# A change to a kernel

A Trainium2 kernel in raw Bass. Each change is traced through the code before it is run; then its result is given, and at the end why.

## The inputs

From the reference program:

~~~python
kernel_name = 'mk_sandwich_d1_jaxref_r8_afa092'
_drawn_inputs = setup_inputs
def setup_inputs(seed: int=0):
    np.random.seed(seed)
    _w = jnp.asarray
    def _L0_attn_setup():
        import jax, jax.numpy as jnp
        import numpy as np
        B, S, E, H = (4, 512, 128, 16)
        D = E // H
        def _phi(x):
            return jax.nn.elu(x) + 1.0
        key = jax.random.key(seed)
        k1, k2, k3 = jax.random.split(key, 3)
        x = jax.random.normal(k1, (B, S, E), dtype=jnp.float32)
        W_qkv = jax.random.normal(k2, (E, 3 * E), dtype=jnp.float32) * E ** (-0.5)
        b_qkv = jnp.zeros((3 * E,), dtype=jnp.float32)
        W_proj = jax.random.normal(k3, (E, E), dtype=jnp.float32) * E ** (-0.5)
        b_proj = jnp.zeros((E,), dtype=jnp.float32)
        return {'x': x, 'W_qkv': W_qkv, 'b_qkv': b_qkv, 'W_proj': W_proj, 'b_proj': b_proj}
    _L0_attn_in = _L0_attn_setup()
    def _L0_ffn_setup():
        import jax, jax.numpy as jnp
        import numpy as np
        EPS = 1e-05
        LN_EPS = 1e-05
        NUM_EXPERTS = 8
        TOP_K = 2
        HIDDEN = 128
        INTER = 256
        def _swiglu(x, wg, wu, wd):
            return jax.nn.silu(x @ wg) * (x @ wu) @ wd
        key = jax.random.key(seed)
        ks = jax.random.split(key, 10)
        B, S, H, I, E = (8, 512, HIDDEN, INTER, NUM_EXPERTS)
        std_h = 1.0 / np.sqrt(H)
        std_i = 1.0 / np.sqrt(I)
        return {'x': jax.random.normal(ks[0], (B, S, H), dtype=jnp.float32), 'ln_scale': jnp.ones((H,), dtype=jnp.float32), 'ln_bias': jnp.zeros((H,), dtype=jnp.float32), 'gate_w': jax.random.normal(ks[1], (E, H), dtype=jnp.float32) * 0.01, 'Wg': jax.random.normal(ks[2], (E, H, I), dtype=jnp.float32) * std_h, 'Wu': jax.random.normal(ks[3], (E, H, I), dtype=jnp.float32) * std_h, 'Wd': jax.random.normal(ks[4], (E, I, H), dtype=jnp.float32) * std_i, 'sWg': jax.random.normal(ks[5], (H, I), dtype=jnp.float32) * std_h, 'sWu': jax.random.normal(ks[6], (H, I), dtype=jnp.float32) * std_h, 'sWd': jax.random.normal(ks[7], (I, H), dtype=jnp.float32) * std_i}
    _L0_ffn_in = _L0_ffn_setup()
    _d = {'L0_attn_x': _L0_attn_in['x'], 'L0_attn_W_qkv': _L0_attn_in['W_qkv'], 'L0_attn_b_qkv': _L0_attn_in['b_qkv'], 'L0_attn_W_proj': _L0_attn_in['W_proj'], 'L0_attn_b_proj': _L0_attn_in['b_proj'], 'L0_ffn_ln_scale': _L0_ffn_in['ln_scale'], 'L0_ffn_ln_bias': _L0_ffn_in['ln_bias'], 'L0_ffn_gate_w': _L0_ffn_in['gate_w'], 'L0_ffn_Wg': _L0_ffn_in['Wg'], 'L0_ffn_Wu': _L0_ffn_in['Wu'], 'L0_ffn_Wd': _L0_ffn_in['Wd'], 'L0_ffn_sWg': _L0_ffn_in['sWg'], 'L0_ffn_sWu': _L0_ffn_in['sWu'], 'L0_ffn_sWd': _L0_ffn_in['sWd']}
    _x0 = _d['L0_attn_x']
    _d['L0_attn_x'] = jax.random.normal(jax.random.fold_in(jax.random.key(seed), 1), (8, 1024, 128), dtype=_x0.dtype)
    del _x0
    return _d
def setup_inputs(seed=0):
    import zlib
    import numpy as np
    out = dict(_drawn_inputs(seed))
    spreads = {'L0_attn_b_qkv': (0.0, 0.1),
     'L0_attn_b_proj': (0.0, 0.1),
     'L0_ffn_ln_scale': (1.0, 0.2),
     'L0_ffn_ln_bias': (0.0, 0.1)}
    factors = {}
    for name, (base, spread) in spreads.items():
        noise = np.random.default_rng([zlib.crc32(name.encode()), seed]).standard_normal(out[name].shape)
        drawn = base * np.exp(spread * noise) if base else spread * noise
        out[name] = jnp.asarray(drawn.astype(out[name].dtype))
    for name, factor in factors.items():
        out[name] = (out[name] * factor).astype(out[name].dtype)
    return out
~~~

## The kernel

This version passes the check below. Parts that the changes do not touch are left out, as marked.

~~~python
import concourse.bass as bass
from concourse import mybir
from contextlib import ExitStack
P = 128
E = 128
B, S = 8, 1024
NT = S // P
HEADS, D = 16, 8
INTER = 256
IC = INTER // P
NE = 8
TOK = B * S
W = 2 * P
CAP = TOK + W
ROW = E + 16
UNITS = 2 * TOK // W + NE
SLOTS = NE * CAP + NE * W
PADS = 2 * (NE * W + NE * W)
TILES = 2
WSLOTS = 4
XDEEP = 4
SLOTS_C = 4
LANES = 4
C_ADD_AT = (9, 14)
C_GROUPS = ((0, 1, 8), (1, 2, 8), (3, 2, 8), (5, 2, 6), (7, 1, 4))
C_HELD = 2
QU = 8
GROUPS = UNITS // QU
HALF = QU // 2
HALVES = UNITS // HALF
YB = 4
FIRST = 5
N1 = 32
N2 = UNITS - N1
J1 = N1 // QU
SEG = 2 * NE
FIRST_DONE = 48
LN_EPS = 1e-5
EPS = 1e-5
SHIFT = 17
THIRD = 0.375
X_STATS_AT = (16, 17, 18, 19, 21, 22, 24, 25)
PHI_AT = (15, 17, 20, 23, 25, 26, 29)
WEIGHTS_AT = (17, 19, 22, 23, 24, 25, 27)
ROUTER_AT = tuple(range(44, 61))
PRODUCTS_AT = (40, 47, 58, 66)
SLOTS_AT = (61, 62, 63, 64)
RANK_AT = 4
FIRST_XNORM = 4
STAGES = 7
LATE = 2
STRAND = 6
SPLIT_STEP = 41
SEVENTH = B - 2
RANKS_OF = {5: SEVENTH, 21: B - 1}
T_AT = (14, 16)
LOGITS_AT = 18
COUNT_AT = 24
X_AHEAD = 3
SLOTS7_FROM = 5
MAIN_FROM = 5
ROUTER_FROM = 18
WEIGHTS_FROM = 21
SLOTS_FROM = 22
TABLE_FROM = 24
U_AFTER = 12
UT_AFTER = (14, 16)
EXP_AFTER = {4: SEVENTH, 20: B - 1}
SCATTER_AFTER = (4, 16)
PADS_AFTER = 27
TABLE1_AT = tuple(range(1, 36, 2))
C_LOAD_AT = (55, 57, 59, 61, 63)
C_FROM = 58
C_STRAND = 3
C_NORM_AFTER = (66, 67)
PACK_AT = 5
XNT_AT = 6
Q_AT = 6
XN_TILES = {1: range(0, 4), 2: range(4, 6), 4: range(6, 8)}
EXP_AT = 5
KEEP = 2 * NT * E + NT
def program(nc, x, w_qkv, b_qkv, w_proj, b_proj, ln_scale, ln_bias, gate_w, wg, wu, wd, swg, swu, swd, out):
    f32, f32r, bf16, i32 = mybir.dt.float32, mybir.dt.float32r, mybir.dt.bfloat16, mybir.dt.int32
    ALU, ACT, AX = mybir.AluOpType, mybir.ActivationFunctionType, mybir.AxisListType
    ds = bass.ds
    x_v = x.rearrange("b (p t) f -> b p (t f)", t=NT)
    out_v = out.rearrange("b (p t) f -> b p (t f)", t=NT)
    wgu_dram = nc.dram_tensor("wgu_dram", (NE, P, 2 * INTER), f32, kind="Internal").ap()
    slots_dram = nc.dram_tensor("slots_dram", (SLOTS, ROW), f32, kind="Internal").ap()
    routed_dram = nc.dram_tensor("routed_dram", (2 * TOK + PADS, E), f32, kind="Internal").ap()
    routed_v = routed_dram[0:2 * TOK, :].rearrange("(b p t) f -> b p (t f)", b=B, p=P)
    ctx = ExitStack()
    with ctx:
        def sb(name, shape, dt=f32):
            return ctx.enter_context(nc.sbuf_tensor(name, shape, dt))
        def pb(name):
            return ctx.enter_context(nc.psum_tensor(name, [P, 512], f32))
        def sem(name):
            return ctx.enter_context(nc.semaphore(name))
        wqkv = sb("wqkv", [P, 3 * E])
        wgu = [sb("wgu_slots", [P, NE, 2 * INTER]), sb("pair_rows", [P, NE, 2 * INTER])]
        wdn = sb("wdn", [P, NE, IC * E])
        swgu = sb("swgu", [P, 2 * INTER])
        swdn = sb("swdn", [P, IC * E])
        ident = sb("ident", [P, P])
        ones = sb("ones", [P, P])
        ones_bf = sb("ones_bf", [P, 512], bf16)
        tri = sb("tri", [P, P], bf16)
        head_mask = sb("head_mask", [P, HEADS])
        bias3 = sb("bias3", [P, 3 * E])
        bias_bf = sb("bias_bf", [P, 3 * E], bf16)
        bias_part = sb("bias_part", [P, 3 * E], bf16)
        bias_acc = sb("bias_acc", [P, 3 * E])
        gate_t = sb("gate_t", [P, NE])
        gate_s = sb("gate_s", [P, NE])
        gate_c = sb("gate_c", [P, NE])
        gate_b = sb("gate_b", [P, NE])
        ln_sc = sb("ln_sc", [P, 1])
        ln_bi = sb("ln_bi", [P, 1])
        ln_bi_w = sb("ln_bi_w", [P, P])
        minus1 = sb("minus1", [P, 1])
        warm = sb("warm", [P, 1])
        rank_of = sb("rank_of", [P, NE])
        region = sb("region", [P, NE])
        tok2 = sb("tok2", [P, B * NT])
        powers = sb("powers", [P, QU])
        lower8 = sb("lower8", [P, NE, NE])
        unit_no = sb("unit_no", [P, UNITS])
        pad_rows = sb("pad_rows", [P, TILES * NE, ROW])
        keep = sb("keep", [P, B, KEEP])
        gu_stage = keep[:, B - 2:B, 0:NE // 2 * 2 * INTER]
        u_rows_ = sb("u_rows", [P, 2, NT, ROW])
        u_row = [u_rows_[:, i, :, :] for i in range(2)]
        slot_i = [sb(f"slot_i{i}", [P, 2 * NT], i32) for i in range(2)]
        spare_rows = keep[:, 4:6, :].rearrange("p b n -> p (b n)")[:, 0:TILES * NE * ROW].rearrange("p (e n) -> p e n", n=ROW)
        xn = sb("xn", [P, NT, ROW])
        xnT = sb("xnT", [P, S])
        q_e = sb("q_e", [P, 2, 512])
        k_e = sb("k_e", [P, 2, 2, E])
        pqT = sb("pqT", [P, S])
        pk = sb("pk", [P, NT, E])
        v1 = sb("v1", [P, NT, ROW])
        kvm = sb("kvm", [P, E + HEADS])
        att = sb("att", [P, NT, E])
        eps_z = sb("eps_z", [1, 2, HEADS])
        zr = sb("zr", [P, 2, 2, HEADS])
        nb_r = [sb(f"nb_r{i}", [P, 2 * NT]) for i in range(2)]
        uT = sb("uT", [P, S])
        st_a = sb("st_a", [P, NT, 6])
        st_r = [sb(f"st_r{i}", [P, 2 * NT, 6]) for i in range(2)]
        sum_a, gap_a, mean_a = (sb(f"{i}_a", [P, NT]) for i in ("sum", "gap", "mean"))
        sum_r, gap_r, mean_r, var_r = (sb(f"{i}_r", [P, 2 * NT]) for i in ("sum", "gap", "mean", "var"))
        ve_a, nt_a, r_a = (sb(f"{i}_a", [P, NT]) for i in ("ve", "nt", "r"))
        ve_r, nt_r = sb("ve_r", [P, 3 * NT]), sb("nt_r", [P, 3 * NT])
        r_r = [sb(f"r_r{i}", [P, 3 * NT]) for i in range(2)]
        r_4 = sb("r_4", [P, NT])
        ve = sb("ve", [P, 2 * NT])
        nt_ = sb("nt_", [P, 2 * NT])
        lg = sb("lg", [P, NT, NE])
        lg2 = sb("lg2", [P, NT, NE])
        cand = sb("cand", [P, NT, NE])
        oh1 = sb("oh1", [P, NT, NE])
        oh2 = sb("oh2", [P, NT, NE])
        oh_bf = sb("oh_bf", [P, NT, NE], bf16)
        total = sb("total", [P, NE])
        total_new = sb("total_new", [P, NE])
        total_bf = sb("total_bf", [P, NE], bf16)
        m1 = sb("m1", [P, NT])
        m2 = sb("m2", [P, NT])
        i2 = sb("i2", [P, NT])
        r_in = sb("r_in", [P, NT, NE + 1])
        r_exp = sb("r_exp", [P, NT, NE + 1])
        esum = sb("esum", [P, NT])
        den = sb("den", [P, NT])
        pos = sb("pos", [P, NT, NE])
        slot_f = sb("slot_f", [P, 2 * NT])
        act_s = sb("act_s", [P, 2, 512])
        hid_s = sb("hid_s", [P, 2, 2, 512])
        act_g = [act_s[:, 0, :], act_s[:, 1, :], q_e[:, 0, :], q_e[:, 1, :]]
        hid = hid_s[:, :, :, :].rearrange("p a c n -> p (a c) n")
        xb = [xn, v1]
        yb = [pk, pqT[:, :].rearrange("p (t n) -> p t n", n=E),
              wgu[0][:, WSLOTS:WSLOTS + 2, :].rearrange("p e n -> p (e n)").rearrange("p (t n) -> p t n", n=E), att]
        xbT = sb("xbT", [P, XDEEP, W])
        yi = sb("yi", [P, 2 * YB, NT], i32)
        other = sb("other", [P, 2 * YB, NT])
        yw = sb("yw", [P, 2 * YB, NT])
        cnt = sb("cnt", [P, NE])
        tl_i = sb("tl_i", [P, SEG], i32)
        tl_s = sb("tl_s", [P, SEG], i32)
        tl = sb("tl", [P, SEG])
        tl8 = sb("tl8", [P, NE, NE])
        cum = sb("cum", [P, NE])
        gain = sb("gain", [P, NE])
        through = sb("through", [P, 1 + NE])
        expert_key = sb("expert_key", [P, NE])
        lower16 = sb("lower16", [P, SEG, SEG])
        len16 = sb("len16", [P, SEG])
        tl16 = sb("tl16", [P, SEG, SEG])
        cum17 = sb("cum17", [P, 1 + SEG])
        base17 = sb("base17", [P, 1 + SEG])
        key17 = sb("key17", [P, 1 + SEG])
        gain16 = sb("gain16", [P, SEG])
        first_row = sb("first_row", [P, N2])
        past = sb("past", [P, N2 * SEG])
        pk_sum = sb("pk_sum", [P, UNITS])
# ... lines 207 to 234 left out
        setup = sem("setup")
        setup_ps = sem("setup_ps")
        attn_ps, xnT_ps, q_ps, kv_ps, sum_ps = sem("attn_ps"), sem("xnT_ps"), sem("q_ps"), sem("kv_ps"), sem("sum_ps")
        uT_ps, logit_ps, rank_ps = sem("uT_ps"), sem("logit_ps"), sem("rank_ps")
        gate_ps, up_ps, y_ps, xbT_ps = sem("gate_ps"), sem("up_ps"), sem("y_ps"), sem("xbT_ps")
# ... lines 240 to 268 left out
        def of(b, n, k=0):
            return b * n + k
        def is_int(b):
            return isinstance(b, int)
        def w_unit(i):
            return wgu[0][:, i % WSLOTS, :]
        def pair(b):
            places = [wgu[1][:, i * NE // 2:(i + 1) * NE // 2, :].rearrange("p e n -> p (e n)") for i in range(2)]
            places += [pad_rows[:, :, :].rearrange("p e n -> p (e n)")[:, 0:2 * NT * E], u_rows_[:, :, :, :].rearrange("p a t n -> p (a t n)")[:, 0:2 * NT * E]]
            return places[b % SLOTS_C].rearrange("p (t c n) -> p t c n", c=2, n=E)
        def late(b):
            return is_int(b) and b >= B - LATE
        def uT_at(b):
            return xnT if is_int(b) and b == B - 1 else uT
        def kept(b, a, z):
            return keep[:, ds(b, 1), a:z].rearrange("p b n -> p (b n)")
        def schedule(step):
            for s in range(B):
                step(s, s % 2)
        def u_bank(k, i):
            return bank_t[1 if is_int(k) and k == B - 1 else 1 - i]
        def x_bank(n):
            return bank_t[0 if n < N1 else n % 2]
        def y_bank(n):
            return bank_h[n % 2]
        def has(b):
            return not is_int(b) or 0 <= b < B
        block = ctx.enter_context(nc.Block())
        @block.sync
        def _(sp):
            def load_x(b):
                if b >= 2:
                    sp.wait_ge(x_loaded[b % 2], 16 * (b // 2))
                sp.dma_start(kept(b, 0, NT * E), x_v[b, :, :]).then_inc(x_loaded[b % 2], 16)
            load_x(0)
            sp.dma_start(wqkv[:, :], w_qkv).then_inc(w_loaded, 16)
            for i in range(3):
                sp.dma_start(bias3[i:i + 1, :], b_qkv.rearrange("(a n) -> a n", a=1)).then_inc(w_loaded, 16)
            sp.dma_start(gate_t[:, :], gate_w.rearrange("e f -> f e"), allow_slow_non_contiguous=True).then_inc(w_loaded, 16)
            sp.dma_start(ln_sc[:, :], ln_scale.rearrange("(f a) -> f a", a=1)).then_inc(w_loaded, 16)
            sp.dma_start(ln_bi[:, :], ln_bias.rearrange("(f a) -> f a", a=1)).then_inc(w_loaded, 16)
# ... lines 310 to 334 left out
            def load_weights(n):
                e = sp.value_load(unit_ei[0:1, n:n + 1], min_val=0, max_val=NE - 1)
                sp.dma_start(w_unit(n), wgu_dram[ds(e, 1), :, :].rearrange("e p n -> p (e n)")).then_inc(w_in[n % WSLOTS], 16)
            def load_unit(n):
                i = n % QU
                row = sp.value_load(unit_row[0:1, n:n + 1], min_val=0, max_val=SLOTS - W)
                sp.dma_start(xb[i // HALF][:, TILES * (i % HALF):TILES * (i % HALF) + TILES, :],
                             slots_dram[ds(row, W), :].rearrange("(p t) n -> p t n", t=TILES)).then_inc(xb_in[i], 16)
            def load_pads():
                sp.wait_ge(pads_ready, 1)
                for e in range(NE):
                    row = sp.value_load(pad_i[0:1, e:e + 1], min_val=0, max_val=NE * CAP - W)
                    sp.dma_start(slots_dram[ds(row, W), :].rearrange("(p t) n -> p (t n)", t=TILES),
                                 pad_rows[:, TILES * e:TILES * e + TILES, :].rearrange("p t n -> p (t n)")).then_inc(pads_in, 16)
            def load_pair(b):
                if b >= SLOTS_C:
                    sp.wait_ge(pair_read, b - SLOTS_C + 1)
                sp.dma_start(pair(b).rearrange("p t c n -> p (t c n)"), routed_v[b, :, :]).then_inc(pair_in[b % SLOTS_C], 16)
            def store(b):
                sp.wait_ge(res_ready, b + 1)
                sp.dma_start(out_v[b, :, :], kept(b, 0, NT * E)).then_inc(stored, 16)
            sp.wait_ge(table_ready, 1)
            sp.wait_ge(w_out, 32)
            for n in range(WSLOTS):
                load_weights(n)
            for lane in lane_out:
                sp.wait_ge(lane, 16 * (2 * NT // LANES) * FIRST)
            sp.wait_ge(xnT_ps, 2 * B)
            for n in range(HALF):
                load_unit(n)
            sp.wait_ge(sum_ps, B)
            for n in range(HALF, QU):
                load_unit(n)
            for n in range(UNITS - WSLOTS):
                sp.wait_ge(up_ps, n + 1)
                if n + WSLOTS == N1:
                    sp.wait_ge(table_ready, 2)
                load_weights(n + WSLOTS)
                if n == PADS_AFTER:
                    load_pads()
                if n % HALF == 0:
                    sp.wait_ge(yi_sb, n // HALF + 1)
                if n + QU < N1 or N1 <= n < UNITS - QU:
                    load_unit(n + QU)
                if n == N1 - 1:
                    sp.wait_ge(pads_in, 16 * NE)
                    for lane in lane_out:
                        sp.wait_ge(lane, 16 * (2 * NT // LANES) * B)
                    for i in range(QU):
                        load_unit(N1 + i)
                if n == C_LOAD_AT[0]:
                    for place in y_out:
                        for done in place:
                            sp.wait_ge(done, 16 * HALF * (FIRST_DONE // HALF // YB))
                if n in C_LOAD_AT:
                    load_pair(C_LOAD_AT.index(n))
            for place in range(YB):
                for done in y_out[place]:
                    sp.wait_ge(done, 16 * HALF * len(range(place, HALVES, YB)))
            for b in range(FIRST, B):
                load_pair(b)
            for b in range(B):
                store(b)
            sp.wait_ge(stored, 16 * B)
        @block.gpsimd
        def _(pool):
            g = nc.gpsimd
            n = [0]
            def link(ins):
                n[0] += 1
                ins.then_inc(setup, 1)
            link(g.memset(ident[:, :], 0.0))
            link(g.memset(ones[:, :], 1.0))
            link(g.memset(ones_bf[:, :], 1.0))
            link(g.memset(tri[:, :], 1.0))
            link(g.memset(head_mask[:, :], 1.0))
            link(g.memset(eps_z[:, :, :], 1e-6))
            link(g.memset(lower8[:, :, :], 1.0))
            link(g.memset(lower16[:, :, :], 1.0))
            link(g.memset(through[:, 0:1], 0.0))
            link(g.memset(cum17[:, 0:1], 0.0))
            link(g.memset(base17[:, SEG:SEG + 1], float(NE * ((1 << SHIFT) + CAP))))
            for i in range(2):
                link(g.memset(u_row[i][:, :, E + 4:ROW], 0.0))
            link(g.memset(v1[:, :, E:E + 1], 1.0))
            link(g.memset(total[:, :], 0.0))
            link(g.memset(total_bf[:, :], 0.0))
            link(g.iota(rank_of[:, :], [[-1, NE]], base=NE, channel_multiplier=0, allow_small_or_imprecise_dtypes=True))
            for e in range(NE):
                link(g.memset(region[:, e:e + 1], float(e * CAP)))
            for e in range(NE):
                link(g.memset(expert_key[:, e:e + 1], float(e * ((1 << SHIFT) + CAP))))
            link(g.iota(first_row[:, :], [[W, N2]], base=0, channel_multiplier=0, allow_small_or_imprecise_dtypes=True))
            for i in range(QU):
                link(g.memset(powers[:, i:i + 1], float(NE ** i)))
            link(g.memset(unit_e[:, 0:2], 0.0))
            link(g.iota(tok2[:, :].rearrange("p (b t) -> p b t", b=B), [[2 * S, B], [2, NT]], base=0, channel_multiplier=2 * NT, allow_small_or_imprecise_dtypes=True))
            link(g.iota(unit_no[:, :], [[1, UNITS]], base=0, channel_multiplier=0, allow_small_or_imprecise_dtypes=True))
            pool.wait_ge(setup, n[0])
            link(g.affine_select(out=ident[:, :], in_=ident[:, :], compare_op=ALU.not_equal, fill=1.0, base=0, pattern=[[-1, P]], channel_multiplier=1))
            link(g.affine_select(out=tri[:, :], in_=tri[:, :], compare_op=ALU.is_gt, fill=0.0, base=0, pattern=[[1, P]], channel_multiplier=-1))
            link(g.affine_select(out=lower8[:, :, :], in_=lower8[:, :, :], compare_op=ALU.is_ge, fill=0.0, base=0, pattern=[[1, NE], [-1, NE]], channel_multiplier=0))
            link(g.affine_select(out=lower16[:, :, :], in_=lower16[:, :, :], compare_op=ALU.is_ge, fill=0.0, base=0, pattern=[[1, SEG], [-1, SEG]], channel_multiplier=0))
            link(g.affine_select(out=head_mask[:, :], in_=head_mask[:, :], compare_op=ALU.is_ge, fill=0.0, base=0, pattern=[[-D, HEADS]], channel_multiplier=1))
            pool.wait_ge(setup, n[0])
            g.affine_select(out=head_mask[:, :], in_=head_mask[:, :], compare_op=ALU.is_ge, fill=0.0, base=D - 1, pattern=[[D, HEADS]], channel_multiplier=-1).then_inc(consts, 1)
            link(g.memset(spare_rows, 0.0))
            link(g.memset(pad_rows[:, :, :], 0.0))
            pool.wait_ge(setup, n[0])
            link(g.iota(spare_rows[:, :, E:E + 1], [[2, TILES * NE], [0, 1]], base=2 * TOK + 2 * NE * W, channel_multiplier=2 * TILES * NE, allow_small_or_imprecise_dtypes=True))
            link(g.iota(pad_rows[:, :, E:E + 1], [[2 * P, TILES * NE], [0, 1]], base=2 * TOK, channel_multiplier=2, allow_small_or_imprecise_dtypes=True))
            pool.wait_ge(setup, n[0])
            pool.sem_inc(spares, 1)
            pool.wait_ge(ew_loaded, 16 * (4 + NE))
            def scatter(k, par):
                pool.wait_ge(slots_ready, k + 1)
                for i in range(2 * NT):
                    t, c = divmod(i, 2)
                    at = k * 2 * NT + i
                    if i % (LANES if k < FIRST else 2 * NT) == 0 and at:
                        for lane in lane_out:
                            pool.wait_ge(lane, 16 * (at // LANES))
                    g.indirect_dma_start(slots_dram, bass.IndirectOffsetOnAxis(ap=slot_i[par][:, c * NT + t:c * NT + t + 1], axis=0),
                                         u_row[par][:, t, :], None).then_inc(lane_out[i % LANES], 16)
            def scatter_y(n):
                h, k = n // HALF, n % HALF
                if k == 0:
                    pool.wait_ge(yi_sb, h + 1)
                for t in range(TILES):
                    pool.wait_ge(y_sb, TILES * n + t + 1)
                    at = TILES * k + t
                    g.indirect_dma_start(routed_dram, bass.IndirectOffsetOnAxis(ap=yi[:, h % (2 * YB), at:at + 1], axis=0), yb[h % YB][:, at, :], None).then_inc(y_out[h % YB][t], 16)
            for k in range(SEVENTH):
                scatter(k, k % 2)
            for n in range(SCATTER_AFTER[0]):
                scatter_y(n)
            scatter(SEVENTH, SEVENTH % 2)
            for n in range(*SCATTER_AFTER):
                scatter_y(n)
            scatter(B - 1, (B - 1) % 2)
            for n in range(SCATTER_AFTER[1], UNITS):
                scatter_y(n)
        @block.tensor
        def _(pe):
            mm = nc.tensor.matmul
            pe.wait_ge(consts, 1)
            def gate_sums():
                pe.wait_ge(setup_ps, 1)
                mm(bank_h[0][:, 0:NE], ones[:, :], gate_s[:, :], start=True, stop=True)
                mm(bank_h[0][:, NE:2 * NE], ln_bi_w[:, :], gate_t[:, :], start=True, stop=True).then_inc(setup_ps, 1)
            def attn(k, uses):
                pe.wait_ge(kvm_sb, of(k, 1, 1))
                pe.wait_ge(pq_sb, of(k, 2, 2))
                for i in uses:
                    if i < 2:
                        pe.wait_ge(pk_sb, of(k, 4, 4))
                    else:
                        pe.wait_ge(att_sb, of(k, 4, i - 1))
                    for h in range(2):
                        t = 2 * i + h
                        mm(bank_p[i % 2][:, 256 * h:256 * h + E + HEADS], pqT[:, t * P:(t + 1) * P], kvm[:, :], start=h == 0, stop=False)
                    sums = bank_p[i % 2][:, :].rearrange("p (h n) -> p h n", h=2)[:, :, E:E + HEADS]
                    mm(sums, ones[0:1, :], eps_z[0:1, :, :], start=False, stop=True).then_inc(attn_ps, 1)
            def transpose_xn(f):
                pe.wait_ge(xn_act, of(f, 1, 1))
                for i in range(2):
                    if has(f - 2):
                        if i == 0:
                            pe.wait_ge(uT_sb, of(f, 2, -2))
                        else:
                            pe.wait_ge(rank_read, f - 1)
                    elif has(f - 1):
                        if i == 0:
                            pe.wait_ge(kvm_sb, f)
                        else:
                            pe.wait_ge(xnT_sb, 2 * f)
                    for t in range(4 * i, 4 * i + 4):
                        last = nc.tensor.transpose(bank_t[i][:, (t % 4) * P:(t % 4 + 1) * P], xn[:, t, 0:E], ident[:, :])
                    last.then_inc(xnT_ps, 1)
            def queries(f):
                for i in range(2):
                    pe.wait_ge(xnT_sb, of(f, 2, i + 1))
                    if not is_int(f) or f > 0:
                        pe.wait_ge(att_sb, of(f, 4, i - 1))
                    mm(bank_p[i][:, :], bias_bf[:, 0:E], ones_bf[:, :], start=True, stop=False)
                    mm(bank_p[i][:, :], wqkv[:, 0:E], xnT[:, i * 512:(i + 1) * 512], start=False, stop=True).then_inc(q_ps, 1)
            def keys_values(f):
                for i in range(4):
                    if i < 2:
                        pe.wait_ge(pq_sb, of(f, 2, i + 1))
                    else:
                        pe.wait_ge(pk_sb, of(f, 4, i - 1))
                    for h in range(2):
                        t = 2 * i + h
                        o = bank_p[i % 2][:, 256 * h:256 * h + 256]
                        mm(o, ones_bf[:, 0:P], bias_bf[:, E:3 * E], start=True, stop=False)
                        last = mm(o, xnT[:, t * P:(t + 1) * P], wqkv[:, E:3 * E], start=False, stop=True)
                    last.then_inc(kv_ps, 1)
                for t in range(NT):
                    if t % 2 == 0:
                        pe.wait_ge(pk_sb, of(f, 4, t // 2 + 1))
                    last = mm(bank_t[0][:, 0:E + 1], pk[:, t, :], v1[:, t, 0:E + 1], start=t == 0, stop=t == NT - 1)
                last.then_inc(sum_ps, 1)
            def shared(m, par, stage):
                half = 1 if stage in (3, 5, 6) else 0
                H = m * 2 + half
                k = par * 2 + half
                first = is_int(m) and m == 0 and half == 0
                def gate_up(c, which):
                    bank = ring[(k + 2 * c + which) % 4]
                    last = mm(bank[:, :], swgu[:, which * INTER + c * P:which * INTER + (c + 1) * P], uT_at(m)[:, half * 512:(half + 1) * 512], start=True, stop=True)
                    last.then_inc(sup_ps if which else sgate_ps, 1)
                if stage in (0, 3):
                    pe.wait_ge(uT_sb, of(m, 2, half + 1))
                    if half:
                        pe.wait_ge(shid_sb, of(m, 4, 1))
                    gate_up(0, 0)
                if stage in (1, 3):
                    if half:
                        pe.wait_ge(ssilu, of(m, 4, 2))
                    gate_up(0, 1)
                if stage in (2, 5):
                    gate_up(1, 0)
                    if not first:
                        pe.wait_ge(sy_sb, of(m, 2, half))
                    gate_up(1, 1)
                if stage in (4, 6):
                    pe.wait_ge(shid_sb, of(m, 4, 2 * half + 2))
                    for t in range(4):
                        for c in range(IC):
                            last = mm(ring[k % 4][:, t * P:(t + 1) * P], hid_s[:, half, c, t * P:(t + 1) * P], swdn[:, c * E:(c + 1) * E], start=c == 0, stop=c == IC - 1)
                    last.then_inc(sy_ps, 1)
            def transpose_u(k, par, uses):
                for i in uses:
                    pe.wait_ge(u_act if i else u_dve, of(k, 1, 1))
                    if i == 1 and has(k + 1):
                        pe.wait_ge(kvm_sb, of(k, 1, 2))
                    if i == 1 and k == B - 1:
                        pe.wait_ge(uT_sb, 2 * k + 1)
                    for t in range(4 * i, 4 * i + 4):
                        last = nc.tensor.transpose(u_bank(k, i)[:, (t % 4) * P:(t % 4 + 1) * P], u_row[par][:, t, 0:E], ident[:, :])
                    last.then_inc(uT_ps, 1)
            def logits(k):
                for t in range(NT):
                    if t % 4 == 0:
                        pe.wait_ge(uT_sb, of(k, 2, t // 4 + 1))
                    last = mm(bank_t[1][:, t * NE:(t + 1) * NE], uT_at(k)[:, t * P:(t + 1) * P], gate_c[:, :], start=True, stop=True)
                last.then_inc(logit_ps, 1)
            def ranks(m):
                pe.wait_ge(oh_ready, of(m, 1, 1))
                o = bank_t[1]
                if m == FIRST:
                    mm(o[:, 128:128 + NE], ones_bf[:, 0:P], total_bf[:, :], start=True, stop=True)
                oh = oh_bf[:, :, :].rearrange("p t e -> p (t e)")
                mm(o[:, 64:128], tri[:, :], oh, start=True, stop=False)
                for s in range(1, NT):
                    mm(o[:, 64 + s * NE:128], ones_bf[:, 0:P], oh[:, 0:(NT - s) * NE], start=False, stop=False)
                mm(o[:, 64:128], ones_bf[:, 0:P], total_bf[:, :].unsqueeze(1).to_broadcast([P, NT, NE]), start=False, stop=True).then_inc(rank_ps, 1)
            def step(s, par):
                m = s - 1
# ... lines 595 to 615 left out
            def late_stages():
                for i in range(LATE * STAGES):
                    shared(B - LATE + i // STAGES, (B - LATE + i // STAGES) % 2, i % STAGES)
            def last_batch(n):
                m = B - 1
                if n in T_AT:
                    transpose_u(m, m % 2, [T_AT.index(n)])
                if n == LOGITS_AT:
                    pe.wait_ge(uT_sb, 2 * B)
                    logits(m)
                if n in RANKS_OF:
                    ranks(RANKS_OF[n])
                if n == COUNT_AT:
                    pe.wait_ge(oh_ready, B + 1)
                    mm(bank_t[1][:, 128:128 + NE], ones_bf[:, 0:P], total_bf[:, :], start=True, stop=True).then_inc(cnt_ps, 1)
            transpose_xn(0)
            gate_sums()
# ... lines 633 to 639 left out
            def load_pack(j):
                pe.reg_load(pack_reg, unit_pack[0:1, ds(j, 1)])
            def group_experts():
                at = {i: 3 * (i if i >= 0 else QU + 2 + i) for i in range(-2, QU)}
                number = pe.snap(pack_reg, min_val=0, max_val=(1 << 3 * (QU + 2)) - 1)
                return {i: ((number >> at[i]) & (NE - 1)).with_bounds(min_val=0, max_val=NE - 1) for i in at}
            def transpose_x(x_bank_, i, j):
                k = i % QU
                pe.wait_ge(xb_in[k], (j + i // QU) * 16 + 16)
                for t in range(TILES):
                    last = nc.tensor.transpose(x_bank_[:, t * P:(t + 1) * P], xb[k // HALF][:, TILES * (k % HALF) + t, 0:E], ident[:, :])
                last.then_inc(xbT_ps, 1)
            def gate_up(j, n_, i, first):
                pe.wait_ge(w_in[i % WSLOTS], j * (16 * QU // WSLOTS) + 16 * (i // WSLOTS) + 16)
                for bank, which, done, read in ((bank_g, 0, gate_ps, silu), (bank_p, 1, up_ps, hid_sb)):
                    if not first or i >= 2:
                        pe.wait_ge(read, n_ - 1)
                    for c in range(IC):
                        last = mm(bank[i % 2][:, c * W:(c + 1) * W], w_unit(i)[:, which * INTER + c * P:which * INTER + (c + 1) * P], xbT[:, i % XDEEP, :], start=True, stop=True)
                    last.then_inc(done, 1)
            def down(n_, i, e, first):
                if not first:
                    pe.wait_ge(y_sb, TILES * n_ - TILES)
                bank = bank_h[i % 2]
                for t in range(TILES):
                    for c in range(IC):
                        last = mm(bank[:, t * E:(t + 1) * E], hid[:, i % XDEEP, c * W + t * P:c * W + (t + 1) * P],
                                  wdn[:, ds(e, 1), c * E:(c + 1) * E].rearrange("p e n -> p (e n)"), start=c == 0, stop=c == IC - 1)
                last.then_inc(y_ps, 1)
# ... lines 669 to 684 left out
            def drain(j, e):
                for i in (QU - 2, QU - 1):
                    n_ = j * QU + i
                    pe.wait_ge(hid_sb, n_ + 1)
                    down(n_, i, e[i], False)
            load_pack(0)
            pe.wait_ge(sy_sb, 2 * (B - LATE))
# ... lines 692 to 697 left out
            for j in range(J1):
                e = group(j, True, j == 0, j == J1 - 1)
            drain(J1 - 1, e)
            pe.wait_ge(silu, N1)
# ... lines 702 to 709 left out
            pe.wait_ge(sy_sb, 2 * B)
            group(J1, False, True, False)
            with pe.Fori(J1 + 1, GROUPS - 1) as j:
                group(j, False, False, False)
            e = group(GROUPS - 1, False, False, True)
            drain(GROUPS - 1, e)
        @block.scalar
        def _(act):
            A = nc.scalar.activation
            def xnT_of(f):
                for i in range(2):
                    act.wait_ge(xnT_ps, of(f, 2, i + 1))
                    A(xnT[:, i * 512:(i + 1) * 512], bank_t[i][:, :], ACT.Copy).then_inc(xnT_sb, 1)
            def exps(f):
                for i in range(2):
                    act.wait_ge(q_ps, of(f, 2, i + 1))
                    A(q_e[:, i, :], bank_p[i][:, :], ACT.Exp, bias=minus1[:, 0:1]).then_inc(q_exp, 1)
                for i in range(4):
                    act.wait_ge(kv_ps, of(f, 4, i + 1))
                    o = bank_p[i % 2][:, :].rearrange("p (h n) -> p h n", h=2)
                    A(v1[:, 2 * i:2 * i + 2, 0:E], o[:, :, E:2 * E], ACT.Copy)
                    A(k_e[:, i % 2, :, :], o[:, :, 0:E], ACT.Exp, bias=minus1[:, 0:1]).then_inc(kv_exp, 1)
            def silu_of(n):
                act.wait_ge(gate_ps, n + 1)
                A(act_g[n % XDEEP], bank_g[n % 2][:, :], ACT.Silu).then_inc(silu, 1)
            def u_of(k, par):
                act.wait_ge(norm_done, of(k, 1, 3))
                for t in range(NT // 2, NT):
                    ins = A(u_row[par][:, t, 0:E], kept(k, t * E, (t + 1) * E), ACT.Identity, bias=nb_r[par][:, t:t + 1], scale=r_r[par][:, NT + t:NT + t + 1])
                ins.then_inc(u_act, 1)
            def xn_of(f, par, tiles):
                act.wait_ge(norm_done, of(f, 1, 1))
                for t in tiles:
                    ins = A(xn[:, t, 0:E], kept(f, t * E, (t + 1) * E), ACT.Identity, bias=nb_r[par][:, NT + t:NT + t + 1], scale=r_r[par][:, 2 * NT + t:2 * NT + t + 1])
                if t == NT - 1:
                    ins.then_inc(xn_act, 1)
            def router_exp(m):
                act.wait_ge(r_ready, of(m, 1, 1))
                A(r_exp[:, :, :], r_in[:, :, :], ACT.Exp).then_inc(r_done, 1)
            def uT_of(k, i):
                if i:
                    A(u_row[k % 2][:, :, E], tok2[:, k * NT:(k + 1) * NT], ACT.Copy)
                act.wait_ge(uT_ps, of(k, 2, i + 1))
                A(uT_at(k)[:, i * 512:(i + 1) * 512], u_bank(k, i)[:, :], ACT.Copy).then_inc(uT_sb, 1)
# ... lines 754 to 784 left out
            def late_stages():
                for i in range(LATE * STAGES):
                    shared(B - LATE + i // STAGES, (B - LATE + i // STAGES) % 2, i % STAGES)
            def last_batch(n):
                m = B - 1
                if n == U_AFTER:
                    u_of(m, m % 2)
                if n in UT_AFTER:
                    uT_of(m, UT_AFTER.index(n))
                if n in EXP_AFTER:
                    router_exp(EXP_AFTER[n])
# ... lines 796 to 802 left out
            def x_of(n):
                act.wait_ge(xbT_ps, n + 1)
                A(xbT[:, n % XDEEP, :], x_bank(n)[:, 0:W], ACT.Copy).then_inc(xbT_sb, 1)
            def y_of(n):
                h, k = n // HALF, n % HALF
                act.wait_ge(y_ps, n + 1)
                if k == 0:
# ... lines 810 to 812 left out
                    else:
                        act.wait_ge((sum_ps, attn_ps, setup_ps, x1_done)[h], (B, 4 * B, 3, B)[h])
                for t in range(TILES):
                    at = TILES * k + t
                    A(yb[h % YB][:, at, :], y_bank(n)[:, t * E:(t + 1) * E], ACT.Copy, scale=yw[:, h % (2 * YB), at:at + 1]).then_inc(y_sb, 1)
            def c_norm(g):
                first, batches, act_tiles = C_GROUPS[g]
                act.wait_ge(rc_ready, g + 1)
                for h in range(batches):
                    for t in range(act_tiles):
                        y = kept(first + h, (NT + t) * E, (NT + t + 1) * E)
                        at = slice(h * NT + t, h * NT + t + 1)
                        ins = A(y, y, ACT.Identity, bias=shift[:, g % 2, at], scale=r_c[:, g % 2, at])
                        if t == act_tiles - 1:
                            ins.then_inc(y_normed, 1)
                        yield
# ... lines 829 to 853 left out
                    pass
        @block.vector
        def _(dv):
            v = nc.vector
            base, n = [0], [0]
            def inc(ins):
                n[0] += 1
                ins.then_inc(dve, 1)
                return n[0]
            def wait(k=None):
                dv.wait_ge(dve, base[0] + (n[0] if k is None else k))
            def link(ins):
                inc(ins)
                wait()
            def rsqrt(dst, var, t):
                k = inc(v.tensor_scalar(dst.bitcast(i32), var.bitcast(i32), -0.5, float(0x5f3759df), ALU.mult, ALU.add))
                yield
                wait(k)
                k = inc(v.tensor_tensor(t, dst, dst, ALU.mult))
                yield
                wait(k)
                k = inc(v.tensor_tensor(t, t, var, ALU.mult))
                yield
                wait(k)
                k = inc(v.scalar_tensor_tensor(out=t, in0=t, scalar=-10.0 / 3.0, in1=t, op0=ALU.add, op1=ALU.mult))
                yield
                wait(k)
                k = inc(v.scalar_tensor_tensor(out=dst, in0=t, scalar=5.0, in1=dst, op0=ALU.add, op1=ALU.mult))
                yield
                wait(k)
                k = inc(v.tensor_tensor(t, dst, dst, ALU.mult))
                yield
                wait(k)
                k = inc(v.scalar_tensor_tensor(out=t, in0=t, scalar=-0.5 * THIRD ** 3, in1=var, op0=ALU.mult, op1=ALU.mult))
                yield
                wait(k)
                k = inc(v.scalar_tensor_tensor(out=dst, in0=t, scalar=1.5 * THIRD, in1=dst, op0=ALU.add, op1=ALU.mult))
                yield
                wait(k)
            def tile_stats(src, st):
                for t in range(NT):
                    k = inc(v.bn_stats(st(t), src(t)))
                    if t < NT - 1:
                        yield
                return k
            def moments(st, mean2, sums, gap, var, eps, k):
                wait(k)
                inc(v.scalar_tensor_tensor(out=sums, in0=st[:, :, 2], scalar=eps, in1=st[:, :, 5], op0=ALU.add, op1=ALU.add))
                k = inc(v.tensor_tensor(gap, st[:, :, 1], st[:, :, 4], ALU.subtract))
                yield
                inc(v.tensor_tensor(mean2, st[:, :, 1], st[:, :, 4], ALU.add))
                wait(k)
                k = inc(v.scalar_tensor_tensor(out=gap, in0=gap, scalar=0.25, in1=gap, op0=ALU.mult, op1=ALU.mult))
                yield
                wait(k)
                k = inc(v.scalar_tensor_tensor(out=var, in0=sums, scalar=1.0 / E, in1=gap, op0=ALU.mult, op1=ALU.add))
                yield
                wait(k)
            v.memset(minus1[:, :], -1.0).then_inc(minus_set, 1)
            link(v.memset(bias_acc[:, :], 0.0))
            link(v.memset(bias_bf[:, :], 0.0))
            def weights_setup():
                dv.wait_ge(consts, 1)
                dv.wait_ge(w_loaded, 16 * 7)
                inc(v.tensor_scalar(gate_s[:, :], gate_t[:, :], ln_sc[:, 0:1], None, ALU.mult))
                v.tensor_scalar(ln_bi_w[:, :], ones[:, :], ln_bi[:, 0:1], None, ALU.mult).then_inc(setup_ps, 1)
                c = inc(v.tensor_scalar(bias3[0:3, 0:2 * E], bias3[0:3, 0:2 * E], 1.0, None, ALU.add))
                yield
                for i in range(3):
                    wait(c)
                    c = inc(v.tensor_copy(bias_part[0:3, :], bias3[0:3, :]))
                    yield
                    wait(c)
                    c = inc(v.scalar_tensor_tensor(out=bias_acc[0:3, :], in0=bias_part[0:3, :], scalar=ident[0:3, i:i + 1], in1=bias_acc[0:3, :], op0=ALU.mult, op1=ALU.add))
                    yield
                    if i < 2:
                        c = inc(v.tensor_tensor(bias3[0:3, :], bias3[0:3, :], bias_part[0:3, :], ALU.subtract))
                        yield
                wait(c)
                v.tensor_copy(bias_bf[0:3, :], bias_acc[0:3, :])
                dv.wait_ge(setup_ps, 2)
                v.tensor_copy(gate_b[:, :], bank_h[0][:, NE:2 * NE])
                v.scalar_tensor_tensor(out=gate_c[:, :], in0=bank_h[0][:, 0:NE], scalar=-1.0 / E, in1=gate_s[:, :], op0=ALU.mult, op1=ALU.add).then_inc(setup_ps, 1)
                yield
            def phi(f):
                for i in range(2):
                    dv.wait_ge(q_exp, of(f, 2, i + 1))
                    v.scalar_tensor_tensor(out=pqT[:, i * 512:(i + 1) * 512], in0=q_e[:, i, :], scalar=1.0, in1=bank_p[i][:, :],
                                           op0=ALU.min, op1=ALU.max).then_inc(pq_sb, 1)
                    yield
                for i in range(4):
                    dv.wait_ge(kv_exp, of(f, 4, i + 1))
                    v.scalar_tensor_tensor(out=pk[:, 2 * i:2 * i + 2, :], in0=k_e[:, i % 2, :, :], scalar=1.0,
                                           in1=bank_p[i % 2][:, :].rearrange("p (h n) -> p h n", h=2)[:, :, 0:E],
                                           op0=ALU.min, op1=ALU.max).then_inc(pk_sb, 1)
                    yield
                dv.wait_ge(sum_ps, of(f, 1, 1))
                v.tensor_tensor(kvm[:, 0:E].rearrange("p (h m) -> p h m", m=D), bank_t[0][:, 0:E].rearrange("p (h m) -> p h m", m=D),
                                head_mask[:, :].unsqueeze(2).to_broadcast([P, HEADS, D]), ALU.mult)
                v.tensor_scalar(kvm[:, E:E + HEADS], head_mask[:, :], bank_t[0][:, E:E + 1], None, ALU.mult).then_inc(kvm_sb, 1)
                yield
            def hidden(n):
                dv.wait_ge(silu, n + 1)
                dv.wait_ge(up_ps, n + 1)
                v.tensor_tensor(hid[:, n % XDEEP, :], act_g[n % XDEEP], bank_p[n % 2][:, :], ALU.mult).then_inc(hid_sb, 1)
            def products(m, par):
                for half in range(2):
                    for c in range(2):
                        count = of(m, 4, 2 * half + c + 1)
                        dv.wait_ge(ssilu, count)
                        dv.wait_ge(sup_ps, count)
                        if not (is_int(m) and m == 0):
                            dv.wait_ge(sy_ps, of(m, 2, half - 1))
                        v.tensor_tensor(hid_s[:, half, c, :], act_s[:, c, :], ring[(par * 2 + half + 2 * c + 1) % 4][:, :], ALU.mult).then_inc(shid_sb, 1)
                        yield
            def attention(f):
                for i in range(4):
                    dv.wait_ge(attn_ps, of(f, 4, i + 1))
                    a = bank_p[i % 2][:, :].rearrange("p (h n) -> p h n", h=2)
                    c = inc(v.reciprocal(zr[:, i % 2, :, :], a[:, :, E:E + HEADS]))
                    yield
                    wait(c)
                    for h in range(2):
                        last = v.tensor_tensor(att[:, 2 * i + h, :].rearrange("p (h m) -> p h m", m=D), a[:, h, 0:E].rearrange("p (h m) -> p h m", m=D),
                                               zr[:, i % 2, h, :].unsqueeze(2).to_broadcast([P, HEADS, D]), ALU.mult)
                    last.then_inc(att_sb, 1)
                    yield
# ... lines 981 to 993 left out
            def x_stats(g, par):
                dv.wait_ge(x_loaded[par], (g - par) * 8 + 16)
                dv.sem_inc(dve_passed, 1)
                yield from tile_stats(lambda t: kept(g, t * E, (t + 1) * E), lambda t: st_r[par][:, NT + t, :])
                yield
# ... lines 999 to 1030 left out
            def att_norm(f):
                k = yield from tile_stats(lambda t: att[:, t, :], lambda t: st_a[:, t, :])
                yield from moments(st_a[:, :, :], mean_a[:, :], sum_a[:, :], gap_a[:, :], ve_a[:, :], E * LN_EPS, k)
                yield from rsqrt(r_a[:, :], ve_a[:, :], nt_a[:, :])
            def bc(a):
                return a.unsqueeze(2).to_broadcast([P, NT, NE])
            def per_e(a):
                return a.unsqueeze(1).to_broadcast([P, NT, NE])
# ... lines 1039 to 1124 left out
            def main(s, par):
                if has(s - 1):
                    yield from residual(s - 1, 1 - par)
                    yield from norms(s - 1, s + 1 if has(s + 1) else None, 1 - par)
                    yield from u_rows(s - 1, 1 - par)
                if has(s):
                    yield from attention(s)
                    yield from att_norm(s)
            def x_first(g, par):
                yield from x_stats(g, par)
                yield from norms(None, g, par)
                if g == 1:
                    yield from x_stats(g + 1, 1 - par)
            def nothing():
                return iter(())
# ... lines 1140 to 1251 left out
            def closing(m, tail):
                yield from slots(m, m % 2)
                for _ in tail:
                    yield
                dv.wait_ge(slots_ready, B)
                v.tensor_copy(total_bf[:, :], total[:, :]).then_inc(oh_ready, 1)
                yield
            def second_last(m):
                yield from slots(m, m % 2)
                yield from weights(m, m % 2)
            def some(strand, count):
                for _ in range(count):
                    next(strand)
                    yield
            def step(s, par):
                side = [(phi(s) if has(s) else nothing(), PHI_AT),
                        (x_first(1, 1) if is_int(s) and s == 0 else x_stats(s + 2, par) if has(s + 2) else nothing(), X_STATS_AT),
                        (weights(s - 2, par) if has(s - 2) and not late(s - 2) else nothing(), WEIGHTS_AT),
                        (router(s - 1, 1 - par) if has(s - 1) else nothing(), ROUTER_AT),
                        (slots(s - 1, 1 - par) if has(s - 1) and s <= SEVENTH else nothing(), SLOTS_AT),
                        (products(s - 1, 1 - par) if has(s - 1) and not late(s - 1) else nothing(), PRODUCTS_AT),
                        (table1() if s == FIRST + 2 else nothing(), TABLE1_AT)]
# ... lines 1274 to 1317 left out
            def unit(n):
                if n % HALF == 0:
                    for _ in tails(n // HALF):
                        pass
                hidden(n)
# ... lines 1323 to 1351 left out
            def c_norm(g):
                first, batches, act_tiles = C_GROUPS[g]
                dv.wait_ge(rc_ready, g + 1)
                for h in range(batches):
                    for t in range(act_tiles, NT):
                        y = kept(first + h, (NT + t) * E, (NT + t + 1) * E)
                        at = slice(h * NT + t, h * NT + t + 1)
                        inc(v.tensor_scalar(y, y, r_c[:, g % 2, at], shift[:, g % 2, at], ALU.mult, ALU.add))
            def c_add(g, k):
                first, batches, _ = C_GROUPS[g]
                for b in range(first, first + batches):
                    wait(k)
                    dv.wait_ge(y_normed, b + 1)
                    v.tensor_tensor(kept(b, 0, NT * E), kept(b, 0, NT * E), kept(b, NT * E, 2 * NT * E), ALU.add).then_inc(res_ready, 1)
                    yield
# ... lines 1367 to 1369 left out
            def last_stage():
                yield from c_sums(0)
                for g in range(C_HELD):
                    sums = c_sums(g + 1)
                    adds = c_add(g - 1, n[0]) if g else iter(())
                    for i, _ in enumerate(c_scale(g)):
                        next(sums, None)
                        if i in C_ADD_AT:
                            next(adds, None)
                        yield
                    for strand in (adds, sums):
                        for _ in strand:
                            yield
                yield True
                for _ in c_scale(C_HELD):
                    yield
                yield from c_add(C_HELD - 1, n[0])
                sums = c_sums(C_HELD + 1)
                for _ in range(2):
                    next(sums)
                    yield
                yield from c_add(C_HELD, n[0])
                yield from sums
                for g in range(C_HELD + 1, len(C_GROUPS)):
                    sums = c_sums(g + 1) if g < last_g else iter(())
                    for _ in c_scale(g):
                        next(sums, None)
                        yield
                    c_norm(g)
                    normed = n[0]
                    yield from sums
                    if g == last_g:
                        yield from c_add(g - 1, before)
# ... lines 1403 to 1423 left out
            dv.wait_ge(sy_ps, 2 * B)
            rest = last_stage()
            held = False
            for n_ in range(N1, UNITS):
                unit(n_)
                for _ in range(C_STRAND):
                    if n_ >= C_FROM and not held:
                        held = next(rest)
            for _ in rest:
                pass
_INS = ['L0_attn_x', 'L0_attn_W_qkv', 'L0_attn_b_qkv', 'L0_attn_W_proj', 'L0_attn_b_proj', 'L0_ffn_ln_scale',
        'L0_ffn_ln_bias', 'L0_ffn_gate_w', 'L0_ffn_Wg', 'L0_ffn_Wu', 'L0_ffn_Wd', 'L0_ffn_sWg', 'L0_ffn_sWu', 'L0_ffn_sWd']
def kernel(**inputs):
    import numpy as _np
    import concourse.bacc as _bacc
    from concourse import mybir as _mybir
    from concourse.bass_utils import run_bass_kernel_spmd as _run
    nc = _bacc.Bacc("TRN2", target_bir_lowering=False, num_devices=1)
    arrays, args = {}, []
    for name in _INS:
        a = _np.ascontiguousarray(inputs[name])
        arrays[f"in_{name}"] = a
        args.append(nc.dram_tensor(f"in_{name}", a.shape, _mybir.dt.from_np(a.dtype), kind="ExternalInput").ap())
    args.append(nc.dram_tensor("out_dram", (B, S, E), _mybir.dt.float32, kind="ExternalOutput").ap())
# ... lines 1448 to 1451 left out
~~~

## The check

Each version is built for the chip and then run in the instruction-level simulator with its race detector on. The run must end, and the outputs must be finite and agree with the reference within bounds. A version can fail by a data race, a semaphore race, a deadlock, NaN or inf, wrong values, a read of memory that it has not written, or a refusal by the build. The simulator fills memory that was never written with NaN and refuses most reads of bytes that still belong to an earlier tile.

## Change 1, to the kernel above

~~~diff
--- before.py
+++ after.py
@@ -1,6 +1,7 @@
 import concourse.bass as bass
 from concourse import mybir
 from contextlib import ExitStack
+import math
 P = 128
 E = 128
 B, S = 8, 1024
@@ -42,9 +43,9 @@
 X_STATS_AT = (16, 17, 18, 19, 21, 22, 24, 25)
 PHI_AT = (15, 17, 20, 23, 25, 26, 29)
 WEIGHTS_AT = (17, 19, 22, 23, 24, 25, 27)
-ROUTER_AT = tuple(range(44, 61))
+ROUTER_AT = tuple(range(43, 59))
 PRODUCTS_AT = (40, 47, 58, 66)
-SLOTS_AT = (61, 62, 63, 64)
+SLOTS_AT = (59, 60, 61, 62)
 RANK_AT = 4
 FIRST_XNORM = 4
 STAGES = 7
@@ -142,7 +143,7 @@
         v1 = sb("v1", [P, NT, ROW])
         kvm = sb("kvm", [P, E + HEADS])
         att = sb("att", [P, NT, E])
-        eps_z = sb("eps_z", [1, 2, HEADS])
+        eps_z = sb("eps_z", [P, 2, HEADS], bf16)
         zr = sb("zr", [P, 2, 2, HEADS])
         nb_r = [sb(f"nb_r{i}", [P, 2 * NT]) for i in range(2)]
         uT = sb("uT", [P, S])
@@ -408,7 +409,6 @@
             link(g.memset(ones_bf[:, :], 1.0))
             link(g.memset(tri[:, :], 1.0))
             link(g.memset(head_mask[:, :], 1.0))
-            link(g.memset(eps_z[:, :, :], 1e-6))
             link(g.memset(lower8[:, :, :], 1.0))
             link(g.memset(lower16[:, :, :], 1.0))
             link(g.memset(through[:, 0:1], 0.0))
@@ -494,7 +494,7 @@
                         t = 2 * i + h
                         mm(bank_p[i % 2][:, 256 * h:256 * h + E + HEADS], pqT[:, t * P:(t + 1) * P], kvm[:, :], start=h == 0, stop=False)
                     sums = bank_p[i % 2][:, :].rearrange("p (h n) -> p h n", h=2)[:, :, E:E + HEADS]
-                    mm(sums, ones[0:1, :], eps_z[0:1, :, :], start=False, stop=True).then_inc(attn_ps, 1)
+                    mm(sums, ones_bf[:, 0:P], eps_z[:, :, :], start=False, stop=True).then_inc(attn_ps, 1)
             def transpose_xn(f):
                 pe.wait_ge(xn_act, of(f, 1, 1))
                 for i in range(2):
@@ -912,6 +912,13 @@
             v.memset(minus1[:, :], -1.0).then_inc(minus_set, 1)
             link(v.memset(bias_acc[:, :], 0.0))
             link(v.memset(bias_bf[:, :], 0.0))
+            rest = 1e-6 / 32
+            for p in range(0, P, 32):
+                mantissa, power = math.frexp(rest)
+                part = math.ldexp(round(mantissa * 256) / 256, power)
+                inc(v.memset(eps_z[p:p + 32, :, :], part))
+                rest -= part
+            wait()
             def weights_setup():
                 dv.wait_ge(consts, 1)
                 dv.wait_ge(w_loaded, 16 * 7)
~~~

### Trace

1. The diff, hunk by hunk.
- `import math`: a host-side name.
- `ROUTER_AT` goes from `range(44, 61)` (17 entries) to `range(43, 59)` (16 entries). `SLOTS_AT` moves from 61..64 to 59..62. Both place Vector work in `step`.
- `eps_z` goes from `[1, 2, HEADS]` fp32 to `[P, 2, HEADS]` bf16.
- The Pool memset of `eps_z` to 1e-6, counted on `setup`, is removed.
- In `attn`, the closing matmul changes from `ones[0:1, :]` by `eps_z[0:1, :, :]` to `ones_bf[:, 0:P]` by `eps_z[:, :, :]`, on `bank_p[i % 2]`, with `attn_ps`.
- Vector gains four memsets of `eps_z[p:p + 32]`, each counted on `dve`, then `wait()`.

2. Space. The old `eps_z` takes 2*16*4 = 128 bytes per partition, reserved on all partitions. The new one takes 2*16*2 = 64 bytes. The footprint shrinks, so no sum is needed.

3. The values. `rest` = 1e-6/32 = 3.125e-8. For p=0, `frexp` gives 3.125e-8 * 2^24 = 0.524288, so mantissa 0.524288 and power -24. Times 256 is 134.2, rounded to 134, so part = 134/256 * 2^-24 = 3.1199e-8. An 8-bit significand is exactly what bf16 holds, so the part is stored exactly. The remainder is 0.2177/256 * 2^-24, about 5.07e-11, and is positive. For p=32 it is rounded to 8 bits in the same way, leaving at most about 1/256 of it, of either sign. `frexp` of a negative remainder gives a negative mantissa, and `round` handles it. Could `rest` be exactly 0? Then part = 0, which is harmless. The magnitudes are about 3e-8, 5e-11, 1e-13 and 1e-16, all far above the smallest normal bf16. The column sum over 128 partitions is 32 * (sum of the four parts), about 1e-6. The matmul computes lhsT.T @ rhs with `ones_bf[:, 0:P]` as a [128,128] of ones, so each output partition gets 1e-6, as before.

4. Matmul legality. Output `sums` is [P, 2, 16] in one bank at columns 128..143 and 384..399. The moving operand is [128, 2, 16], so the shapes agree. K is 128 in both operands, which start at partition 0. Both dtypes are bf16. Does mixing a bf16 matmul into a group begun with fp32 matter? `queries` opens a group with `bias_bf` by `ones_bf` and continues with `wqkv` by `xnT` in fp32, and accumulation is FP32 in PSUM per the Trainium skill's PSUM page. The mix is therefore per instruction and lands in the same fp32 words. A low-precision accumulation check would concern the output dtype, and `bank_p` is fp32.

5. Written bits. For h=0, `start=True` clears the bank's bits and sets columns 0..143. For h=1, `start=False` overwrites columns 256..399, whose bits are clear. The epsilon matmul then adds onto set bits at 128..143 and 384..399. The new stationary has 128 columns, as `ones[0:1, :]` did, so all four quadrants are written as before.

6. Who orders the Vector writes of `eps_z` before the first PE read? The old memset came before Pool's `consts` increment, on which PE waits at its start. The new memsets are on Vector, and the PE instruction that reads them has no direct wait on `dve`. In `attn(0, ...)`, PE waits `kvm_sb >= 1`, `pq_sb >= 2`, and `pk_sb >= 4` or `att_sb`. The first three are Vector increments made in `phi(0)`. Between the memsets and `phi` stands `wait()`, which expands to `dv.wait_ge(dve, base[0] + n[0])`. `link` has already counted two, and the four `inc` calls make n[0] = 6. Vector therefore stalls until `dve` reaches 6, meaning all four memsets are complete, before it issues anything later. `pq_sb` and `kvm_sb` come from later Vector instructions, so memset completion -> `dve` wait -> `phi` instruction -> `kvm_sb` -> PE is a full chain. It does not rely on queue order.

7. Is `dve` used consistently? `base` and `n` are Python counters, and `inc` raises n for each real increment. Every later `wait` uses base[0] + n[0] or a k returned by `inc`, so adding four shifts all of them together. Could a left-out line use an absolute count on `dve`? The printed users are all relative, `c_add(g - 1, n[0])` among them. Each memset increments `dve` while no other engine does. The value 6 can be met only by all six increments, since each adds 1.

8. The memset operands. The slices start at partitions 0, 32, 64 and 96, quadrant starts, each with 32 partitions. They are written to SBUF as bf16, 32 elements each, by an engine allowed to write SBUF. The four writes are disjoint, so their order among themselves is free. The two-SBUF-input hang rule needs tensor inputs, and memset has none.

9. The removed Pool memset. `link` does `n[0] += 1` and increments `setup` by one, and the following `pool.wait_ge(setup, n[0])` uses the Python count, which falls together with it. Does any other engine wait on an absolute `setup` value? None is printed. The semaphore `setup_ps` is separate, and its waits at 1, 2 and 3 are untouched.

10. `ones_bf` now feeds the matmul. It is written by `link(g.memset(ones_bf[:, :], 1.0))`, followed by `pool.wait_ge(setup, n[0])` twice before the instruction that increments `consts`. PE's first line waits `consts >= 1`. The operand is `[P, 512]`, and the slice 0:128 is inside it.

11. The name `rest`. In the Vector function, `rest = 1e-6 / 32` is later rebound by `rest = last_stage()` before the final loop. Does any nested generator capture `rest`? In the printed ones none does, and the float is finished with by then. `p` and `part` are plain locals, and `p` in rearrange strings is unrelated.

12. The router schedule. The `side` list pairs a generator with slots. `ROUTER_AT` has lost one entry: 17 against 16. The code of `router` and the consumer in `step` are left out. If each entry means one `next`, a generator with 17 yields would leave a piece undone unless it is drained. The router would then start at 43 and end at 58, with slots starting at 59, directly behind. Before, it was 44..60 and 61. The adjacency is preserved. Whether the 17th entry was spare depends on unseen lines.

13. Can the earlier router placement deadlock across engines? Vector's router waits for `logit_ps`, and PE issues `logits` at its own place in `step`, left out. Moving the router one slot earlier in the Vector order matters only if PE's logits depend on a Vector item at slots 43..44. `PRODUCTS_AT` has 40, 47, 58 and 66. Logits need `uT_sb`, a Scalar increment behind `uT_ps`, which needs `u_dve` and `kvm_sb >= s+1` from `phi` at position 29 or before. Those Vector items come earlier, `u_dve` in `u_rows` from `main`. The router's later entries relative to the product at 58 are a shift of at most two. The product waits `ssilu`, `sup_ps` and `sy_ps`, while the ranks matmul waits `oh_ready` from the router, which arrives no later than before. Advancing the router's producers helps `ranks`.

14. Data hazards of the shift. `slots` reads `rank_ps` results in `bank_t[1]`, guarded by semaphores. `transpose_xn` protects `bank_t[1]` with `rank_read`, which goes by count and not by position. Vector's own chains use `wait(k)` with relative counts, so moving strands leaves them ordered.

15. Weighing. The numeric change, the operands, the counters and the ordering of `eps_z` all close on printed lines. The riskiest new access is PE's read of `eps_z` in the first `attn`, closed by the added `wait()` ahead of `phi` and by `pe.wait_ge(kvm_sb, of(k, 1, 1))`. The residue is the 16-entry `ROUTER_AT`, which hangs on unseen lines, with no printed line against it. The forecast is that the version passes.

Verdict before the run: it passes the check (chance of passing: 84 in 100).

### Result

The version passed the check.

## Why change 1 passed

A near version failed with a data race:

~~~text
RaceCondition: Serialization hazard (Pool instruction with Q7 core 2 writing SBUF partitions 32-47 then Pool instruction with Q7 core 0 writing SBUF partitions 32-47): the earlier instruction is Pool instruction #9 and engine Pool is only synchronized with Pool instructions through #4 when the current instruction issues; two Q7 cores both reading, or both writing, the same 16 SBUF partitions at the same time can corrupt data and hang the Pool engine (seen on trn2 hardware). Make the Pool engine wait for the earlier instruction's completion before it issues the current one.
Earlier instruction:
[cut]
~~~

From that version to this one:

~~~diff
--- before.py
+++ after.py
@@ -410,10 +410,4 @@
             link(g.memset(tri[:, :], 1.0))
             link(g.memset(head_mask[:, :], 1.0))
-            rest = 1e-6 / 32
-            for p in range(0, P, 32):
-                mantissa, power = math.frexp(rest)
-                part = math.ldexp(round(mantissa * 256) / 256, power)
-                link(g.memset(eps_z[p:p + 32, :, :], part))
-                rest -= part
             link(g.memset(lower8[:, :, :], 1.0))
             link(g.memset(lower16[:, :, :], 1.0))
@@ -919,4 +913,11 @@
             link(v.memset(bias_acc[:, :], 0.0))
             link(v.memset(bias_bf[:, :], 0.0))
+            rest = 1e-6 / 32
+            for p in range(0, P, 32):
+                mantissa, power = math.frexp(rest)
+                part = math.ldexp(round(mantissa * 256) / 256, power)
+                inc(v.memset(eps_z[p:p + 32, :, :], part))
+                rest -= part
+            wait()
             def weights_setup():
                 dv.wait_ge(consts, 1)
~~~

The four `eps_z` memsets start at partitions 0, 32, 64 and 96, and the engine that runs them decides the case. The passing version issues them as `inc(v.memset(eps_z[p:p + 32, :, :], part))` on Vector, which has no Q7 cores.

The near version used `link(g.memset(eps_z[p:p + 32, :, :], part))` on Pool. `link` only increments `setup`, and the next `pool.wait_ge(setup, n[0])` comes after the whole run of memsets. Cores are counted from an operand's start partition, so a start-0 memset over 128 partitions has core 2 on 32-47, while the `p = 32` slice has core 0 there. The message names exactly these cores and partitions, with Pool synchronized only through #4. The later instruction is the `p = 32` memset, the only Pool write in the printed code that starts at partition 32, and the earlier one, #9, likely the `head_mask` memset just before the loop. The rule, from the message and the settled core mapping, is that two cores may not write the same 16 partitions without a wait or an explicit drain. Different destination tensors do not help.

The move gives up the order that `consts` gave to PE. The added `wait()` replaces it: `dve` must reach 6 before Vector issues `phi`, whose `pq_sb`, `pk_sb` and `kvm_sb` PE awaits in `attn`.

On a chip. No chip run of this version is shown, and a pass in the simulator leaves that open.

The trace in hindsight. The forecast was right. Step 6 decided it: the `dve` wait at 6, then `phi`, then `kvm_sb` orders the new writes before PE reads them.

Step 3 is false in "1e-13 and 1e-16": recounted, the third part is about -1.06e-14 and the fourth about 2.3e-17. Its conclusion stands, since all are normal bf16 values and the sum stays about 1e-6.

Step 8 checked the start partitions but not what they would mean on Pool, the near version's fault. Steps 12 to 14 rested on left-out lines of `router`, `step` and `slots`, and step 7 partly on unseen users of `dve`. The pass settles the 16-entry `ROUTER_AT` and the earlier `SLOTS_AT` for the check.

To carry over. When a memset is split into slices that start above partition 0, check which engine runs it: on Pool, recount the Q7 cores from each start and look for a wait after earlier unwaited writes to those partitions, whatever tensor they name. If it moves to another engine, find the new chain to its first reader.
